# A change to a kernel

A Trainium2 kernel in raw Bass. Each change is traced through the code before it is run; then its result is given, and at the end why.

## The inputs

From the reference program:

~~~python
kernel_name = 'mk_hybrid_d1_jaxref_r8_b79f65'
~~~

The reference program's inputs, by name, type and shape:

~~~text
L0_attn_a_x: float32 [1, 2048, 128]
L0_attn_a_Wq: float32 [128, 128]
L0_attn_a_Wk: float32 [128, 128]
L0_attn_a_Wv: float32 [128, 128]
L0_attn_a_Wo: float32 [128, 128]
L0_attn_b_Wq: float32 [256, 128]
L0_attn_b_Wkv_down: float32 [64, 128]
L0_attn_b_Wk_up: float32 [256, 64]
L0_attn_b_Wv_up: float32 [256, 64]
L0_attn_b_Wo: float32 [128, 256]
L0_ffn_wi_w: float32 [512, 128]
L0_ffn_wo_w: float32 [128, 512]
L0_ffn_lora_As: float32 [8, 16, 128]
L0_ffn_lora_Bs: float32 [8, 512, 16]
L0_ffn_top_k_indices: int32 [2]
L0_ffn_top_k_values: float32 [2]
~~~

## The kernel

This version passes the check below.

~~~python
import numpy as np
import concourse.bass as bass
from concourse import mybir
from contextlib import ExitStack
def build(nc, x_in, a_wqT, a_wkT, a_wv, a_woT, b_wqT, b_wdT, b_wkT, b_wvT, b_woT,
          wiT, woT, lora_a, lora_bT, top_idx, top_val, row_expert, out):
    f32, f16, i32 = mybir.dt.float32, mybir.dt.float16, mybir.dt.int32
    ALU, ACT, AX = mybir.AluOpType, mybir.ActivationFunctionType, mybir.AxisListType.X
    ds = bass.ds
    P = 128
    N, D = x_in.shape
    TT = N // P
    BK = 512
    TB = BK // P
    NB = TT // TB
    EPS = 1e-5
    A_HEADS = 16
    AD = D // A_HEADS
    H, HD, LR = 8, 32, b_wdT.shape[1]
    HPG = 4
    HG = 2
    SCALE = float(HD) ** -0.5
    QC = 256
    NCH = N // QC
    QT = QC // P
    KB = N // P
    KP = KB // 2
    SK = 3 * HD
    STACK_DMAS = 16 * 4 * HPG, 16 * 6 * HPG
    MROW = 16 * 2
    SR = SK + 2
    U = 8
    KQ = KP // 2
    NM, NE = 4, 2
    F = wiT.shape[1]
    FT = F // P
    E2 = 2
    OF_FFN = 1, 3
    ER = lora_a.shape[0]
    ctx = ExitStack()
    with ctx:
        def sb(name, shape, dt=f32):
            return ctx.enter_context(nc.sbuf_tensor(name, shape, dt))
        def sem(name):
            return ctx.enter_context(nc.semaphore(name))
        x = sb("x", [P, TT, D])
        awq, awk, awv, awo = (sb(n, [P, D]) for n in ("awq", "awk", "awv", "awo"))
        bwq, bwd, bwk = sb("bwq", [P, H * HD]), sb("bwd", [P, LR]), sb("bwk", [LR, H * HD])
        bwv, bwo = sb("bwv", [LR, H * HD]), sb("bwo", [P, HG, D])
        wi, wo = sb("wi", [P, F]), sb("wo", [P, FT, D])
        la, lb = sb("la", [ER, D]), sb("lb", [ER, F])
        idx_i, rowx = sb("idx_i", [ER, E2], i32), sb("rowx", [ER, 1])
        tv = sb("tv", [P, E2])
        ident, zero16 = sb("ident", [P, P]), sb("zero16", [P, BK], f16)
        ones = sb("ones", [P, HD])
        idx_f, pick = sb("idx_f", [ER, E2]), sb("pick", [ER, E2])
        lbx = sb("lbx", [ER, E2, F])
        weff = sb("weff", [P, E2, F])
        wh, wl = sb("wh", [P, E2, F], f16), sb("wl", [P, E2, F], f16)
        stats, mean = sb("stats", [P, TT, 6]), sb("mean", [P, TT])
        std, rstd = sb("std", [P, TT]), sb("rstd", [P, TT])
        diff, shift = sb("diff", [P, TT]), sb("shift", [P, TT])
        wide = sb("wide", [P, 2, N])
        h = wide[:, 0, :].rearrange("p (t d) -> p t d", d=D)
        hT = wide[:, 1, :]
        hTh, hTl = (hT.bitcast(f16)[:, n * N:(n + 1) * N] for n in range(2))
        cmat, t1, zs = sb("cmat", [P, D]), sb("t1", [P, D]), sb("zs", [P, D])
        zmax, zsum, zrec = sb("zmax", [P, 1]), sb("zsum", [P, 1]), sb("zrec", [P, 1])
        ze, zn = sb("ze", [P, D]), sb("zn", [P, D])
        ntm, mix = sb("ntm", [P, D]), sb("mix", [P, D])
        work = sb("work", [P, (FT + 4) * BK])
        banks = work[:, :].rearrange("p (t n) -> p t n", n=BK)
        r, r0, r1 = banks[:, 0:FT, :], banks[:, FT:FT + 2, :], banks[:, FT + 2:FT + 4, :]
        latT = sb("latT", [LR, N])
        high, low = sb("high", [P, 2 * HG, N], f16), sb("low", [P, 2 * HG, N], f16)
        Qs, Ks = sb("Qs", [P, NCH, H, QC], f16), sb("Ks", [P, H, N], f16)
        V = sb("V", [P, KB, H * HD])
        vst = sb("vst", [P, HG, 2, P])
        prob = [half.rearrange("p (k h q) -> p k h q", k=2, q=QC)
                for half in (high[:, :, :].bitcast(f32).rearrange("p s n -> p (s n)"), work[:, :])]
        pair = low[:, :, :].bitcast(f32).rearrange("p s (h q) -> p (s h) q", q=QC).rearrange("p (k h) q -> p k h q", k=2)
        mpart, mcol = sb("mpart", [P, H, U]), sb("mcol", [P, H * QT])
        mh, ml = sb("mh", [H * QT, P], f16), sb("ml", [H * QT, P], f16)
        oraw, osum, orec = sb("oraw", [P, BK]), sb("osum", [P, BK]), sb("orec", [P, BK])
        lst = oraw[0:LR, 0:2 * P]
        oT = wide
        ps = ctx.enter_context(nc.psum_tensor("ps", [P, 8, BK], f32))
        MB0, EB0, OB, SB = 0, NM, NM + NE, NM + NE + 1
        VB = OB
        HB0, YB = 4, 0
        s_in = [sem(f"s_in{b}") for b in range(NB)]
        s_wa, s_wf, s_wb, s_out = (sem(n) for n in ("s_wa", "s_wf", "s_wb", "s_out"))
        s_gp, s_dv, s_shift = sem("s_gp"), sem("s_dv"), sem("s_shift")
        s_const, s_pick, s_weffp, s_weff = sem("s_const"), sem("s_pick"), sem("s_weffp"), sem("s_weff")
        s_st, s_ve = sem("s_st"), sem("s_ve")
        s_std, s_h, s_tr, s_hT = sem("s_std"), sem("s_h"), sem("s_tr"), sem("s_hT")
        s_hTh, s_wh, s_wsplit = sem("s_hTh"), sem("s_wh"), sem("s_wsplit")
        s_ap, s_az, s_am = sem("s_ap"), sem("s_az"), sem("s_am")
        s_ze, s_mask = sem("s_ze"), sem("s_mask")
        s_mixp, s_x1 = sem("s_mixp"), sem("s_x1")
        s_hid, s_r0, s_r1, s_r, s_dn, s_xf = (sem(n) for n in ("s_hid", "s_r0", "s_r1", "s_r", "s_dn", "s_xf"))
        s_lat, s_latc, s_qk, s_hi, s_lo, s_lst, s_vp, s_vc = (sem(n) for n in ("s_lat", "s_latc", "s_qk", "s_hi", "s_lo", "s_lst", "s_vp", "s_vc"))
        s_stack, s_lows, s_ones = [sem(f"s_stack{g}") for g in range(HG)], sem("s_lows"), sem("s_ones")
        s_sm, s_maxed, s_mcol, s_mT, s_mneg, s_mrow = (sem(n) for n in ("s_sm", "s_maxed", "s_mcol", "s_mT", "s_mneg", "s_mrow"))
        s_se, s_p, s_pv, s_vst = (sem(n) for n in ("s_se", "s_p", "s_pv", "s_vst"))
        s_pair = [sem(f"s_pair{g}") for g in range(HG)]
        s_quad, s_sum = [sem(f"s_quad{g}") for g in range(HG)], [sem(f"s_sum{g}") for g in range(HG)]
        s_oraw, s_osum, s_orec, s_oT = (sem(n) for n in ("s_oraw", "s_osum", "s_orec", "s_oT"))
        s_norm = sem("s_norm")
        s_wop, s_x3 = sem("s_wop"), sem("s_x3")
        block = ctx.enter_context(nc.Block())
        K_HIGH, K_LOW, Q_HIGH, Q_LOW = (0, 2), 1, (0, 1), 2
        def stack_of(n, row, hd):
            rows = slice(row * HD, (row + 1) * HD)
            return Qs[rows, :, hd, :] if n else Ks[rows, hd, :]
        def sum_of_pair(engine, q, odd, g):
            engine.wait_ge(s_p, q * 2 * U + (odd * U + NE + 4 * g + 4))
            hs = slice(g * HPG, (g + 1) * HPG)
            engine.tensor_tensor(pair[:, odd, hs, :], prob[odd][:, 0, hs, :], prob[odd][:, 1, hs, :],
                                 ALU.add).then_inc(s_pair[g], 1)
        def sum_of_four(engine, q, g):
            engine.wait_ge(s_pair[g], q * 2 + 4)
            hs = slice(g * HPG, (g + 1) * HPG)
            engine.tensor_tensor(pair[:, 1, hs, :], pair[:, 0, hs, :], pair[:, 1, hs, :], ALU.add).then_inc(s_quad[g], 1)
        nat = lambda t: t.rearrange("(t p) d -> p t d", p=P)
        @block.sync
        def _(sp):
            for b in range(NB):
                sp.dma_start(x[:, b * TB:(b + 1) * TB, :], nat(x_in)[:, b * TB:(b + 1) * TB, :]).then_inc(s_in[b], 16)
            for dst, src in ((awk, a_wkT), (awq, a_wqT), (awv, a_wv), (awo, a_woT)):
                sp.dma_start(dst[:, :], src).then_inc(s_wa, 16)
            for dst, src in ((bwq, b_wqT), (bwd, b_wdT), (bwk, b_wkT), (bwv, b_wvT)):
                sp.dma_start(dst[:, :], src).then_inc(s_wb, 16)
            sp.dma_start(bwo[:, :, :], b_woT.rearrange("(g p) d -> p g d", p=P)).then_inc(s_wb, 16)
            for g in range(HG):
                for n, (stack, rows) in enumerate(((Ks, K_HIGH), (Qs, Q_HIGH))):
                    slot = 2 * g + n
                    sp.wait_ge(s_hi, NB * (slot + 1))
                    for hh in range(HPG):
                        for row in rows:
                            dst = stack_of(n, row, HPG * g + hh)
                            src = high[hh * HD:(hh + 1) * HD, slot, :]
                            if n:
                                src = src.rearrange("r (c q) -> r c q", q=QC)
                            sp.dma_start(dst, src).then_inc(s_stack[g], 16)
            for n in range(2):
                slot = 2 + n
                sp.wait_ge(s_lo, NB * (slot + 1))
                for hh in range(HPG):
                    src = low[hh * HD:(hh + 1) * HD, slot, :]
                    if n:
                        src = src.rearrange("r (c q) -> r c q", q=QC)
                    sp.dma_start(stack_of(n, Q_LOW if n else K_LOW, HPG + hh), src).then_inc(s_stack[1], 16)
            def max_rows(chunk):
                sp.wait_ge(s_mneg, 2 * chunk + 2)
                for row, part in ((SK, mh), (SK + 1, ml)):
                    dst = Qs[row:row + 1, ds(chunk, 1), :, :].rearrange("o c h q -> o (c h q)")
                    sp.dma_start(dst, part[:, :]).then_inc(s_mrow, 16)
            max_rows(0)
            with sp.Fori(0, NCH - 1) as c:
                max_rows(c + 1)
            for b in range(NB):
                sp.wait_ge(s_xf, NB + b + 2)
                sp.dma_start(nat(out)[:, b * TB:(b + 1) * TB, :], x[:, b * TB:(b + 1) * TB, :]).then_inc(s_out, 16)
            sp.wait_ge(s_out, 16 * NB)
        @block.gpsimd
        def _(gp):
            gp.memset(ident[:, :], 0.0).then_inc(s_gp, 1)
            gp.wait_ge(s_gp, 1)
            gp.affine_select(out=ident[:, :], in_=ident[:, :], compare_op=ALU.not_equal, fill=1.0,
                             base=0, pattern=[[-1, P]], channel_multiplier=1).then_inc(s_const, 1)
            gp.memset(ones[:, :], 1.0).then_inc(s_const, 1)
            gp.memset(zero16[:, :], 0.0).then_inc(s_const, 1)
            gp.wait_ge(s_const, 3)
            gp.memset(Ks[SK:SR, :, :], 1.0).then_inc(s_ones, 1)
            gp.wait_ge(s_ones, 1)
            gp.wait_ge(s_az, 3)
            blocks = zs[:, :].rearrange("p (b j) -> p b j", j=AD)
            gp.affine_select(out=blocks, in_=blocks, compare_op=ALU.is_ge, fill=-1e30, base=0,
                             pattern=[[-AD, A_HEADS], [0, AD]], channel_multiplier=1).then_inc(s_gp, 1)
            gp.wait_ge(s_gp, 2)
            gp.affine_select(out=blocks, in_=blocks, compare_op=ALU.is_ge, fill=-1e30, base=AD - 1,
                             pattern=[[AD, A_HEADS], [0, AD]], channel_multiplier=-1).then_inc(s_mask, 1)
            gp.wait_ge(s_weff, E2)
            gp.tensor_copy(wh[:, :, :], weff[:, :, :]).then_inc(s_wh, 1)
            gp.wait_ge(s_wh, 1)
            gp.tensor_tensor(wl[:, :, :], weff[:, :, :], wh[:, :, :], ALU.subtract).then_inc(s_wsplit, 1)
            gp.wait_ge(s_lows, 2)
            gp.wait_ge(s_stack[1], STACK_DMAS[1])
            for g in range(HG):
                gp.sem_inc(s_pair[g], 2)
                gp.sem_inc(s_quad[g], 1)
            def of_both(q):
                gp.wait_ge(s_quad[0], q + 1)
                sum_of_pair(gp, q, 0, 0)
                gp.wait_ge(s_quad[1], q + 1)
                sum_of_pair(gp, q, 0, 1)
                gp.wait_ge(s_sum[0], q + 1)
                sum_of_pair(gp, q, 1, 0)
                gp.wait_ge(s_sum[1], q + 1)
                sum_of_pair(gp, q, 1, 1)
                sum_of_four(gp, q, 0)
            with gp.Fori(0, (NCH - 1) * KQ) as q:
                of_both(q)
            with gp.Fori((NCH - 1) * KQ, NCH * KQ) as q:
                gp.wait_ge(s_quad[0], q + 1)
                sum_of_pair(gp, q, 0, 0)
                gp.wait_ge(s_sum[0], q + 1)
                sum_of_pair(gp, q, 1, 0)
                sum_of_four(gp, q, 0)
        @block.scalar
        def _(act):
            for dst, src in ((la, lora_a), (lb, lora_bT), (wi, wiT)):
                act.dma_start(dst[:, :], src).then_inc(s_wf, 16)
            act.dma_start(wo[:, :, :], woT.rearrange("(t p) d -> p t d", p=P)).then_inc(s_wf, 16)
            act.dma_start(rowx[:, :], row_expert).then_inc(s_wf, 16)
            act.dma_start(idx_i[:, :], top_idx.partition_broadcast(ER)).then_inc(s_wf, 16)
            act.dma_start(tv[:, :], top_val.partition_broadcast(P)).then_inc(s_wf, 16)
            def ln(k):
                act.wait_ge(s_ve, k + 1)
                act.activation(std[:, :], std[:, :], ACT.Sqrt).then_inc(s_std, 1)
                act.wait_ge(s_shift, k + 1)
                for t in range(TT // 2, TT):
                    act.activation(h[:, t, :], x[:, t, :], ACT.Identity, bias=shift[:, t:t + 1],
                                   scale=rstd[:, t:t + 1]).then_inc(s_norm, 1)
                if k in OF_FFN:
                    for b in range(NB):
                        act.wait_ge(s_tr, NB * k + b + 1)
                        act.copy(hTh[:, b * BK:(b + 1) * BK], ps[:, b, :]).then_inc(s_hTh, 1)
                    return
                for b in range(NB // 2, NB):
                    act.wait_ge(s_tr, NB * k + b + 1)
                    act.wait_ge(s_hT, NB * k + b)
                    act.copy(hT[:, b * BK:(b + 1) * BK], ps[:, b, :]).then_inc(s_hT, 1)
            def ffn(k):
                with act.Fori(0, NB) as c:
                    for ft in range(FT):
                        act.wait_ge(s_hid, c * FT + (k * NB * FT + ft + 1))
                        act.wait_ge(s_r, c * FT + (k * NB * FT + ft + 1))
                        act.activation(r0[:, ft % 2, :], ps[:, HB0 + 2 * (ft % 2), :], ACT.Relu).then_inc(s_r0, 1)
            ln(0)
            act.wait_ge(s_am, 1)
            act.activation(ze[:, :], zs[:, :], ACT.Exp, bias=zmax[:, :], accum_out=zsum[:, :]).then_inc(s_ze, 1)
            ln(1)
            ffn(0)
            ln(2)
            for b in range(NB):
                act.wait_ge(s_lat, b + 1)
                act.copy(latT[:, b * BK:(b + 1) * BK], ps[0:LR, 4 + b, :]).then_inc(s_latc, 1)
            for n in range(2 * HG * NB):
                act.wait_ge(s_qk, n + 1)
                act.copy(high[:, n // NB, (n % NB) * BK:(n % NB + 1) * BK], ps[:, n % 4, :]).then_inc(s_hi, 1)
            with act.Fori(0, KP) as n:
                act.wait_ge(s_vp, n + 1)
                act.copy(lst, latT[:, ds(n * 2 * P, 2 * P)]).then_inc(s_lst, 1)
                act.wait_ge(s_vp, n + 2)
                act.copy(V[:, ds(n * 2, 2), :].rearrange("p a b -> p (a b)"), ps[:, VB, :]).then_inc(s_vc, 1)
            act.sem_inc(s_p, NE)
            act.preload_act_table(ACT.Exp)
            def exponentials(chunk, p, odd, between={}):
                n = chunk * KP + p
                for u in range(U):
                    g, k, hp = u // 4, (u // 2) % 2, u % 2
                    if u % 4 == 0:
                        act.wait_ge(s_pair[g], n + 1)
                    if u % 2 == 0:
                        act.wait_ge(s_pv, n * 4 + (2 * g + k + 1))
                    if u % 4 == 2:
                        act.wait_ge(s_pv, n * 4 + (2 * g + 6))
                        act.copy(vst[:, g, :, :], V[:, ds(p * 2, 2), g * P:(g + 1) * P]).then_inc(s_vst, 1)
                    act.wait_ge(s_se, n * U + (u + 1))
                    hs = slice(HPG * g + 2 * hp, HPG * g + 2 * hp + 2)
                    act.activation(prob[odd][:, k, hs, :].rearrange("p a b -> p (a b)"), ps[:, EB0 + u % NE, :],
                                   ACT.Exp, scale=SCALE).then_inc(s_p, 1)
                    if u in between:
                        between[u]()
            def take_values(chunk):
                act.wait_ge(s_pv, chunk * KP * 4 + (KP * 4 + 8))
                act.wait_ge(s_oT, chunk * HG + HG)
                act.copy(oraw[:, :], ps[:, OB, :]).then_inc(s_oraw, 1)
            def take_sums(chunk):
                for g in range(HG):
                    act.wait_ge(s_sum[g], chunk * KQ + (KQ + 1))
                act.wait_ge(s_orec, chunk * U + 1)
                act.copy(osum[:, :], ps[:, SB, :]).then_inc(s_osum, 1)
            def chunk_of(c):
                with act.Fori(0, KQ - 1) as i:
                    exponentials(c, i * 2 + 1, 1)
                    exponentials(c, i * 2 + 2, 0)
                exponentials(c, KP - 1, 1)
            exponentials(0, 0, 0)
            with act.Fori(0, NCH - 1) as c:
                chunk_of(c)
                exponentials(c + 1, 0, 0, {2: lambda: take_values(c), 7: lambda: take_sums(c)})
            chunk_of(NCH - 1)
            take_sums(NCH - 1)
            take_values(NCH - 1)
            ln(3)
            ffn(1)
        @block.vector
        def _(dve):
            chain = [0]
            def link(ins):
                chain[0] += 1
                ins.then_inc(s_dv, 1)
                dve.wait_ge(s_dv, chain[0])
            def statistics(b):
                for j in range(TB):
                    t = ds(b * TB + j, 1)
                    dve.bn_stats(stats[:, t, :], x[:, t, :]).then_inc(s_st, 1)
            def ln(k):
                dve.wait_ge(s_st, TT * (k + 1))
                even, odd = stats[:, :, 1], stats[:, :, 4]
                dve.tensor_tensor(mean[:, :], even, odd, ALU.add).then_inc(s_dv, 1)
                dve.tensor_tensor(std[:, :], stats[:, :, 2], stats[:, :, 5], ALU.add).then_inc(s_dv, 1)
                chain[0] += 2
                link(dve.tensor_tensor(diff[:, :], even, odd, ALU.subtract))
                dve.tensor_scalar(mean[:, :], mean[:, :], 0.5, None, ALU.mult).then_inc(s_dv, 1)
                chain[0] += 1
                link(dve.tensor_tensor(diff[:, :], diff[:, :], diff[:, :], ALU.mult))
                link(dve.scalar_tensor_tensor(std[:, :], diff[:, :], D / 4.0, std[:, :], ALU.mult, ALU.add))
                dve.tensor_scalar(std[:, :], std[:, :], 1.0 / D, EPS, ALU.mult, ALU.add).then_inc(s_ve, 1)
                dve.wait_ge(s_std, k + 1)
                link(dve.reciprocal(rstd[:, :], std[:, :]))
                dve.scalar_tensor_tensor(shift[:, :], mean[:, :], -1.0, rstd[:, :], ALU.mult, ALU.mult).then_inc(s_shift, 1)
                for t in range(TT // 2):
                    dve.tensor_scalar(h[:, t, :], x[:, t, :], mean[:, t:t + 1], rstd[:, t:t + 1],
                                      ALU.subtract, ALU.mult).then_inc(s_h, 1)
                if k in OF_FFN:
                    for b in range(NB):
                        dve.wait_ge(s_hTh, OF_FFN.index(k) * NB + b + 1)
                        cols = slice(b * BK, (b + 1) * BK)
                        dve.tensor_tensor(hTl[:, cols], ps[:, b, :], hTh[:, cols], ALU.subtract).then_inc(s_hT, 1)
                    return
                for b in range(NB // 2):
                    dve.wait_ge(s_tr, NB * k + b + 1)
                    dve.tensor_copy(hT[:, b * BK:(b + 1) * BK], ps[:, b, :]).then_inc(s_hT, 1)
            def ffn(k):
                def mix_experts(c, ft):
                    n = c * FT + (k * NB * FT + ft)
                    dve.wait_ge(s_hid, n + 1)
                    dve.tensor_scalar(r1[:, ft % 2, :], ps[:, HB0 + 2 * (ft % 2) + 1, :], 0.0, tv[:, 1:2],
                                      ALU.max, ALU.mult).then_inc(s_r1, 1)
                    dve.wait_ge(s_r1, n + 1)
                    dve.wait_ge(s_r0, n + 1)
                    dve.wait_ge(s_dn, n + 1)
                    dve.scalar_tensor_tensor(r[:, ft, :], r0[:, ft % 2, :], tv[:, 0:1], r1[:, ft % 2, :],
                                             ALU.mult, ALU.add).then_inc(s_r, 1)
                def add_result(c):
                    dve.wait_ge(s_dn, c * FT + (k * NB * FT + 2 * FT))
                    xs = x[:, ds(c * TB, TB), :].rearrange("p a b -> p (a b)")
                    dve.tensor_tensor(xs, ps[:, YB, :], xs, ALU.add).then_inc(s_xf, 1)
                    if k == 0:
                        dve.wait_ge(s_xf, c + 2)
                        statistics(c)
                mix_experts(0, 0)
                with dve.Fori(0, NB - 1) as c:
                    for ft in range(1, FT):
                        mix_experts(c, ft)
                    mix_experts(c + 1, 0)
                    add_result(c)
                for ft in range(1, FT):
                    mix_experts(NB - 1, ft)
                add_result(NB - 1)
            for b in range(NB):
                dve.wait_ge(s_in[b], 16)
                statistics(b)
            ln(0)
            dve.wait_ge(s_wf, 16 * 7)
            link(dve.tensor_copy(idx_f[:, :], idx_i[:, :]))
            link(dve.tensor_scalar(pick[:, :], idx_f[:, :], rowx[:, 0:1], None, ALU.is_equal))
            for e in range(E2):
                dve.tensor_scalar(lbx[:, e, :], lb[:, :], pick[:, e:e + 1], None, ALU.mult).then_inc(s_pick, 1)
            for n, dst in enumerate((cmat, t1)):
                dve.wait_ge(s_ap, n + 1)
                dve.tensor_copy(dst[:, :], ps[:, 4 + n, 0:D]).then_inc(s_az, 1)
            dve.wait_ge(s_ap, 3)
            dve.tensor_scalar(zs[:, :], ps[:, 4, 0:D], float(AD) ** -0.5, None, ALU.mult).then_inc(s_az, 1)
            for e in range(E2):
                dve.wait_ge(s_weffp, e + 1)
                dve.tensor_tensor(weff[:, e, :], ps[:, 6 + e, :], wi[:, :], ALU.add).then_inc(s_weff, 1)
            dve.wait_ge(s_mask, 1)
            link(dve.reduce_max(zrec[:, :], zs[:, :], axis=AX))
            dve.tensor_scalar(zmax[:, :], zrec[:, :], -1.0, None, ALU.mult).then_inc(s_am, 1)
            dve.wait_ge(s_ze, 1)
            dve.wait_ge(s_am, 1)
            link(dve.reciprocal(zrec[:, :], zsum[:, :]))
            dve.tensor_scalar(zn[:, :], ze[:, :], zrec[:, 0:1], None, ALU.mult).then_inc(s_az, 1)
            for n, (dst, bank) in enumerate(((ntm, 5), (mix, 4))):
                dve.wait_ge(s_ap, n + 4)
                dve.tensor_copy(dst[:, :], ps[:, bank, 0:D]).then_inc(s_az, 1)
            for b in range(NB):
                dve.wait_ge(s_mixp, b + 1)
                xs = x[:, b * TB:(b + 1) * TB, :].rearrange("p a b -> p (a b)")
                dve.tensor_tensor(xs, ps[:, b, :], xs, ALU.add).then_inc(s_x1, 1)
                dve.wait_ge(s_x1, b + 1)
                statistics(b)
            dve.sem_inc(s_r, 2)
            ln(1)
            ffn(0)
            ln(2)
            for n in range(2 * HG * NB):
                cols = slice((n % NB) * BK, (n % NB + 1) * BK)
                dve.wait_ge(s_hi, n + 1)
                dve.tensor_tensor(low[:, n // NB, cols], ps[:, n % 4, :], high[:, n // NB, cols],
                                  ALU.subtract).then_inc(s_lo, 1)
                if n % NB == NB - 1 and n < 2 * NB:
                    slot = n // NB
                    of_q = slot % 2
                    dve.wait_ge(s_lo, n + 1)
                    for hh in range(HPG):
                        dst = stack_of(of_q, Q_LOW if of_q else K_LOW, hh)
                        src = low[hh * HD:(hh + 1) * HD, slot, :]
                        if of_q:
                            src = src.rearrange("r (c q) -> r c q", q=QC)
                        last = dve.tensor_copy(dst, src)
                    last.then_inc(s_lows, 1)
            dve.sem_inc(s_maxed, NM)
            dve.sem_inc(s_oT, HG)
            dve.sem_inc(s_orec, 1)
            def maxima(chunk, hd, units=range(U)):
                for u in units:
                    dve.wait_ge(s_sm, chunk * H * U + (hd * U + (u + 1)))
                    dve.reduce_max(mpart[:, ds(hd, 1), u:u + 1], ps[:, MB0 + u % NM, :], axis=AX).then_inc(s_maxed, 1)
            def maxima_and_sum(chunk, hd, q):
                maxima(chunk, hd, range(0, 5))
                sum_of_four(dve, q, 1)
                maxima(chunk, hd, range(5, U))
            def columns(chunk):
                dve.wait_ge(s_maxed, chunk * H * U + (H * U + NM))
                dve.reduce_max(mcol[:, :], mpart[:, :, :].rearrange("p h (t j) -> p (h t) j", t=QT),
                               axis=AX).then_inc(s_mcol, 1)
                dve.wait_ge(s_mcol, chunk + 1)
            def split(chunk):
                dve.wait_ge(s_mT, chunk + 1)
                dve.wait_ge(s_mrow, chunk * MROW)
                mT = ps[0:H * QT, MB0 + 2 % NM, 0:P]
                dve.tensor_scalar(mh[:, :], mT, -1.0, None, ALU.mult).then_inc(s_mneg, 1)
                dve.wait_ge(s_mneg, chunk * 2 + 1)
                dve.scalar_tensor_tensor(ml[:, :], mT, -1.0, mh[:, :], ALU.mult, ALU.subtract).then_inc(s_mneg, 1)
            RP = BK // U
            def reciprocals(chunk, piece):
                dve.wait_ge(s_osum, chunk + 2)
                dve.wait_ge(s_oT, chunk * HG + HG)
                dve.reciprocal(orec[:, ds(piece * RP, RP)], osum[:, ds(piece * RP, RP)]).then_inc(s_orec, 1)
            def normalise(chunk):
                dve.wait_ge(s_oraw, chunk + 2)
                dve.wait_ge(s_orec, chunk * U + (U + 1))
                for g in range(HG):
                    dve.tensor_tensor(oT[:, g, ds(chunk * QC, QC)], oraw[:, g * QC:(g + 1) * QC],
                                      orec[:, g * QC:(g + 1) * QC], ALU.mult).then_inc(s_oT, 1)
            def with_maxima(c, of_last):
                with dve.Fori(0, KQ - 1) as i:
                    maxima(c + 1, i * 2 + 2)
                    if of_last:
                        reciprocals(c - 1, i * 2)
                    maxima_and_sum(c + 1, i * 2 + 3, c * KQ + i)
                    if of_last:
                        reciprocals(c - 1, i * 2 + 1)
                columns(c + 1)
                maxima(c + 2, 0, range(0, 2))
                split(c + 1)
                if of_last:
                    reciprocals(c - 1, U - 2)
                    reciprocals(c - 1, U - 1)
                maxima(c + 2, 0, range(2, U))
                if of_last:
                    normalise(c - 1)
                maxima_and_sum(c + 2, 1, c * KQ + (KQ - 1))
            with dve.Fori(0, H) as hd:
                maxima(0, hd)
            columns(0)
            maxima(1, 0, range(0, 2))
            split(0)
            maxima(1, 0, range(2, U))
            maxima(1, 1)
            with_maxima(0, False)
            with dve.Fori(1, NCH - 1) as c:
                with_maxima(c, True)
            with dve.Fori(0, KQ) as i:
                q = i + (NCH - 1) * KQ
                dve.wait_ge(s_quad[1], q + 1)
                sum_of_pair(dve, q, 0, 1)
                reciprocals(NCH - 2, i * 2)
                dve.wait_ge(s_sum[1], q + 1)
                sum_of_pair(dve, q, 1, 1)
                sum_of_four(dve, q, 1)
                reciprocals(NCH - 2, i * 2 + 1)
            normalise(NCH - 2)
            for piece in range(U):
                reciprocals(NCH - 1, piece)
            normalise(NCH - 1)
            for b in range(NB):
                dve.wait_ge(s_wop, b + 1)
                xs = x[:, b * TB:(b + 1) * TB, :].rearrange("p a b -> p (a b)")
                dve.tensor_tensor(xs, ps[:, b, :], xs, ALU.add).then_inc(s_x3, 1)
                dve.wait_ge(s_x3, b + 1)
                statistics(b)
            ln(3)
            ffn(1)
        @block.tensor
        def _(pe):
            mm = pe.matmul
            def transposed(k, then=None):
                for b in range(NB):
                    half = NB // 2
                    if b < half:
                        pe.wait_ge(s_h, TT // 2 * k + (b + 1) * TB)
                    else:
                        pe.wait_ge(s_norm, TT // 2 * k + (b - half + 1) * TB)
                    for t in range(TB):
                        last = pe.transpose(ps[:, b, t * P:(t + 1) * P], h[:, b * TB + t, :], ident[:, :])
                    last.then_inc(s_tr, 1)
                    if then:
                        then(b)
            def ffn(k):
                def hidden(c, ft):
                    pe.wait_ge(s_hT, c + (k * 2 * NB + NB + 1))
                    pe.wait_ge(s_r, c * FT + (k * NB * FT + ft + 1))
                    for e in range(E2):
                        for n, (w, h16) in enumerate(((wh, hTh), (wh, hTl), (wl, hTh))):
                            last = mm(ps[:, HB0 + 2 * (ft % 2) + e, :], w[:, e, ft * P:(ft + 1) * P],
                                      h16[:, ds(c * BK, BK)], start=(n == 0), stop=(n == 2))
                    last.then_inc(s_hid, 1)
                def down(c, ft):
                    pe.wait_ge(s_r, c * FT + (k * NB * FT + ft + 3))
                    if ft == 0:
                        pe.wait_ge(s_xf, c + (k * NB + 1))
                    for t in range(TB):
                        last = mm(ps[:, YB, t * P:(t + 1) * P], r[:, ft, t * P:(t + 1) * P], wo[:, ft, :],
                                  start=(ft == 0 and t == 0), stop=(ft == FT - 1), skip_group_check=True)
                    last.then_inc(s_dn, 1)
                def chunk(c, more):
                    for ft in range(1, FT):
                        hidden(c, ft)
                        down(c, ft - 1)
                    if more:
                        hidden(c + 1, 0)
                    down(c, FT - 1)
                hidden(0, 0)
                with pe.Fori(0, NB - 1) as c:
                    chunk(c, True)
                chunk(NB - 1, False)
            pe.wait_ge(s_const, 3)
            def lora(e):
                pe.wait_ge(s_pick, e + 1)
                mm(ps[:, 6 + e, :], la[:, :], lbx[:, e, :], start=True, stop=True).then_inc(s_weffp, 1)
            def gram(b):
                for t in range(b * TB, (b + 1) * TB):
                    last = mm(ps[:, 4, 0:D], h[:, t, :], h[:, t, :], start=(t == 0), stop=(t == TT - 1))
                if b == NB - 1:
                    last.then_inc(s_ap, 1)
            transposed(0, gram)
            pe.wait_ge(s_wa, 64)
            pe.wait_ge(s_az, 1)
            mm(ps[:, 5, 0:D], cmat[:, :], awk[:, :], start=True, stop=True).then_inc(s_ap, 1)
            lora(0)
            pe.wait_ge(s_az, 2)
            mm(ps[:, 4, 0:D], t1[:, :], awq[:, :], start=True, stop=True).then_inc(s_ap, 1)
            lora(1)
            pe.wait_ge(s_az, 4)
            mm(ps[:, 5, 0:D], zn[:, :], awv[:, :], start=True, stop=True).then_inc(s_ap, 1)
            pe.wait_ge(s_az, 5)
            mm(ps[:, 4, 0:D], ntm[:, :], awo[:, :], start=True, stop=True).then_inc(s_ap, 1)
            pe.wait_ge(s_az, 6)
            pe.wait_ge(s_hT, NB)
            for b in range(NB):
                for t in range(b * TB, (b + 1) * TB):
                    last = mm(ps[:, b, (t % TB) * P:(t % TB + 1) * P], hT[:, t * P:(t + 1) * P], mix[:, :],
                              start=True, stop=True)
                last.then_inc(s_mixp, 1)
            pe.wait_ge(s_x1, NB)
            pe.sem_inc(s_dn, FT)
            pe.wait_ge(s_wsplit, 1)
            pe.sem_inc(s_xf, 1)
            transposed(1)
            ffn(0)
            pe.wait_ge(s_xf, NB + 1)
            transposed(2)
            pe.wait_ge(s_hT, 3 * NB)
            pe.wait_ge(s_wb, 16 * 5)
            for b in range(NB):
                mm(ps[0:LR, 4 + b, :], bwd[:, :], hT[:, b * BK:(b + 1) * BK], start=True, stop=True).then_inc(s_lat, 1)
            pe.wait_ge(s_latc, NB)
            for n in range(2 * HG * NB):
                slot, b = n // NB, n % NB
                g, of_q = slot // 2, slot % 2
                w, rhs = (bwq, hT) if of_q else (bwk, latT)
                if n >= 4:
                    pe.wait_ge(s_lo, n - 3)
                mm(ps[:, n % 4, :], w[:, g * P:(g + 1) * P], rhs[:, b * BK:(b + 1) * BK],
                   start=True, stop=True).then_inc(s_qk, 1)
            pe.wait_ge(s_lo, 2 * HG * NB)
            pe.sem_inc(s_pv, 8)
            for g in range(HG):
                pe.sem_inc(s_sum[g], 1)
            pe.sem_inc(s_oraw, 1)
            pe.sem_inc(s_osum, 1)
            def score_max(chunk, hd, u):
                t, j = u // 4, u % 4
                pe.wait_ge(s_maxed, chunk * H * U + (hd * U + (u + 1)))
                at = chunk if isinstance(chunk, int) else chunk % NCH
                mm(ps[:, MB0 + u % NM, :], Qs[0:SK, ds(at, 1), ds(hd, 1), t * P:(t + 1) * P],
                   Ks[0:SK, ds(hd, 1), j * BK:(j + 1) * BK], start=True, stop=True).then_inc(s_sm, 1)
            def max_transpose(chunk):
                pe.wait_ge(s_mcol, chunk + 1)
                pe.wait_ge(s_maxed, chunk * H * U + (H * U + 3))
                pe.transpose(ps[0:H * QT, MB0 + 2 % NM, 0:P], mcol[:, :], ident[:, :]).then_inc(s_mT, 1)
            def score_exp(chunk, p, u):
                g, k, hp = u // 4, (u // 2) % 2, u % 2
                pe.wait_ge(s_p, (chunk * KP + p) * U + (u + 1))
                for a in range(2):
                    hd = HPG * g + 2 * hp + a
                    last = mm(ps[:, EB0 + u % NE, a * QC:(a + 1) * QC], Ks[0:SR, hd, ds(p * 2 * P + k * P, P)],
                              Qs[0:SR, ds(chunk, 1), hd, :], start=True, stop=True)
                last.then_inc(s_se, 1)
            def weigh(n, odd, g, k):
                if k == 0:
                    pe.wait_ge(s_vst, n * HG + (g + 1))
                pe.wait_ge(s_p, n * U + (NE + 4 * g + 2 * k + 2))
                for j in range(HPG):
                    last = mm(ps[j * HD:(j + 1) * HD, OB, g * QC:(g + 1) * QC], vst[:, g, k, j * HD:(j + 1) * HD],
                              prob[odd][:, k, HPG * g + j, :], start=False, stop=True, skip_group_check=True)
                last.then_inc(s_pv, 1)
            def total(q, g):
                pe.wait_ge(s_quad[g], q + 2)
                for j in range(HPG):
                    last = mm(ps[j * HD:(j + 1) * HD, SB, g * QC:(g + 1) * QC], ones[:, :],
                              pair[:, 1, HPG * g + j, :], start=False, stop=True, skip_group_check=True)
                last.then_inc(s_sum[g], 1)
            def clear(bank):
                mm(ps[:, bank, :], zero16[:, 0:P], zero16[:, :], start=True, stop=True)
            def first(chunk, head_of, rest):
                n, odd = chunk * KP, 0
                pe.wait_ge(s_mrow, chunk * MROW + MROW)
                for u in range(U):
                    score_max(*head_of, u)
                    score_exp(chunk, 0, u)
                    if rest and u == 1:
                        weigh(n - 1, 1 - odd, 1, 1)
                    if u == 4:
                        pe.wait_ge(s_oraw, chunk + 1)
                        clear(OB)
                    if u == 5:
                        weigh(n, 0, 0, 0)
                    if rest and u == 6:
                        total(chunk * KQ - 1, 0)
                if rest:
                    total(chunk * KQ - 1, 1)
                weigh(n, 0, 0, 1)
                weigh(n, 0, 1, 0)
            def first_four(chunk, heads=(None, None)):
                pair_of_blocks(chunk, 1, 1, heads[0])
                pe.wait_ge(s_osum, chunk + 1)
                clear(SB)
                pair_of_blocks(chunk, 2, 0, heads[1], q=chunk * KQ)
            ALL, WITH_TRANSPOSE = [[u] for u in range(U)], [[0], [1], [], [], [2], [3], [4, 5], [6, 7]]
            def pair_of_blocks(chunk, p, odd, head_of=None, transpose=False, q=None):
                n = chunk * KP + p
                for u in range(U):
                    if transpose and u == 2:
                        max_transpose(chunk + 1)
                    if transpose and u == 4:
                        pe.wait_ge(s_mneg, chunk * 2 + 4)
                    if head_of:
                        for v in (WITH_TRANSPOSE if transpose else ALL)[u]:
                            score_max(*head_of, v)
                    score_exp(chunk, p, u)
                    if u == 1:
                        weigh(n - 1, 1 - odd, 1, 1)
                    if u == 3:
                        weigh(n, odd, 0, 0)
                    if u == 5:
                        weigh(n, odd, 0, 1)
                    if u == 6 and q is not None:
                        total(q, 0)
                    if u == 7:
                        weigh(n, odd, 1, 0)
                    if u == 7 and q is not None:
                        total(q, 1)
            def values(n, k):
                if k == 0:
                    pe.wait_ge(s_lst, n + 1)
                    pe.wait_ge(s_vc, n + 1)
                last = mm(ps[:, VB, k * H * HD:(k + 1) * H * HD], lst[:, k * P:(k + 1) * P], bwv[:, :],
                          start=True, stop=True)
                if k:
                    last.then_inc(s_vp, 1)
            pe.sem_inc(s_vc, 1)
            pe.sem_inc(s_vp, 1)
            for g in range(HG):
                pe.wait_ge(s_stack[g], STACK_DMAS[g])
                pe.wait_ge(s_lows, 2)
                with pe.Fori(g * HPG, (g + 1) * HPG) as hd:
                    for u in range(U):
                        score_max(0, hd, u)
                        if u == 2 or u == 6:
                            values(hd, u // 4)
            pe.wait_ge(s_vc, KP + 1)
            for u in range(U):
                if u == 2:
                    max_transpose(0)
                    pe.wait_ge(s_mneg, 2)
                score_max(1, 0, u)
            first(0, (1, 1), False)
            with pe.Fori(0, NCH - 1) as c:
                first_four(c, ((c + 1, 2), (c + 1, 3)))
                with pe.Fori(1, KQ - 1) as i:
                    pair_of_blocks(c, i * 2 + 1, 1, (c + 1, i * 2 + 2))
                    pair_of_blocks(c, i * 2 + 2, 0, (c + 1, i * 2 + 3), q=c * KQ + i)
                pair_of_blocks(c, KP - 1, 1, (c + 2, 0), True)
                first(c + 1, (c + 2, 1), True)
            first_four(NCH - 1)
            with pe.Fori(1, KQ - 1) as i:
                pair_of_blocks(NCH - 1, i * 2 + 1, 1)
                pair_of_blocks(NCH - 1, i * 2 + 2, 0, q=i + (NCH - 1) * KQ)
            pair_of_blocks(NCH - 1, KP - 1, 1)
            weigh(NCH * KP - 1, 1, 1, 1)
            total(NCH * KQ - 1, 0)
            total(NCH * KQ - 1, 1)
            pe.wait_ge(s_maxed, (NCH * H + 2) * U + NM)
            for b in range(NB):
                pe.wait_ge(s_oT, HG * ((b + 1) * BK // QC + 1))
                for t in range(b * TB, (b + 1) * TB):
                    for g in range(HG):
                        last = mm(ps[:, b, (t % TB) * P:(t % TB + 1) * P], oT[:, g, t * P:(t + 1) * P], bwo[:, g, :],
                                  start=(g == 0), stop=(g == HG - 1))
                last.then_inc(s_wop, 1)
            transposed(3)
            ffn(1)
def kernel(**inputs):
    import concourse.bacc as bacc
    from concourse.bass_utils import run_bass_kernel_spmd
    a = {k: np.asarray(v) for k, v in inputs.items()}
    T = lambda v: np.ascontiguousarray(v.T)
    x = a["L0_attn_a_x"]
    experts, rank, d = a["L0_ffn_lora_As"].shape
    f = a["L0_ffn_lora_Bs"].shape[1]
    arrays = {
        "x_in": np.ascontiguousarray(x.reshape(-1, d)),
        "a_wqT": T(a["L0_attn_a_Wq"]), "a_wkT": T(a["L0_attn_a_Wk"]),
        "a_wv": np.ascontiguousarray(a["L0_attn_a_Wv"]), "a_woT": T(a["L0_attn_a_Wo"]),
        "b_wqT": T(a["L0_attn_b_Wq"]), "b_wdT": T(a["L0_attn_b_Wkv_down"]),
        "b_wkT": T(a["L0_attn_b_Wk_up"]), "b_wvT": T(a["L0_attn_b_Wv_up"]), "b_woT": T(a["L0_attn_b_Wo"]),
        "wiT": T(a["L0_ffn_wi_w"]), "woT": T(a["L0_ffn_wo_w"]),
        "lora_a": np.ascontiguousarray(a["L0_ffn_lora_As"].reshape(experts * rank, d)),
        "lora_bT": np.ascontiguousarray(a["L0_ffn_lora_Bs"].transpose(0, 2, 1).reshape(experts * rank, f)),
        "top_idx": np.ascontiguousarray(a["L0_ffn_top_k_indices"]),
        "top_val": np.ascontiguousarray(a["L0_ffn_top_k_values"]),
        "row_expert": np.repeat(np.arange(experts, dtype=np.float32), rank)[:, None],
    }
    nc = bacc.Bacc("TRN2", target_bir_lowering=False, num_devices=1)
    aps = [nc.dram_tensor(k, v.shape, mybir.dt.from_np(v.dtype), kind="ExternalInput").ap() for k, v in arrays.items()]
    out = nc.dram_tensor("out", arrays["x_in"].shape, mybir.dt.float32, kind="ExternalOutput").ap()
    build(nc, *aps, out)
    r = run_bass_kernel_spmd(nc, [arrays], core_ids=[0])
    return r.results[0]["out"].reshape(x.shape)
~~~

## The check

Each version is built for the chip and then run in the instruction-level simulator with its race detector on. The run must end, and the outputs must be finite and agree with the reference within bounds. A version can fail by a data race, a semaphore race, a deadlock, NaN or inf, wrong values, a read of memory that it has not written, or a refusal by the build. The simulator fills memory that was never written with NaN and refuses most reads of bytes that still belong to an earlier tile.

## Change 1, to the kernel above

~~~diff
--- before.py
+++ after.py
@@ -87,7 +87,7 @@
         ps = ctx.enter_context(nc.psum_tensor("ps", [P, 8, BK], f32))
         MB0, EB0, OB, SB = 0, NM, NM + NE, NM + NE + 1
         VB = OB
-        HB0, YB = 4, 0
+        HB, YB = (2, 4, 6, 4), 0
         s_in = [sem(f"s_in{b}") for b in range(NB)]
         s_wa, s_wf, s_wb, s_out = (sem(n) for n in ("s_wa", "s_wf", "s_wb", "s_out"))
         s_gp, s_dv, s_shift = sem("s_gp"), sem("s_dv"), sem("s_shift")
@@ -236,8 +236,8 @@
                 with act.Fori(0, NB) as c:
                     for ft in range(FT):
                         act.wait_ge(s_hid, c * FT + (k * NB * FT + ft + 1))
-                        act.wait_ge(s_r, c * FT + (k * NB * FT + ft + 1))
-                        act.activation(r0[:, ft % 2, :], ps[:, HB0 + 2 * (ft % 2), :], ACT.Relu).then_inc(s_r0, 1)
+                        act.wait_ge(s_r, c * FT + (k * NB * FT + ft + 3))
+                        act.activation(r0[:, ft % 2, :], ps[:, HB[ft], :], ACT.Relu).then_inc(s_r0, 1)
             ln(0)
             act.wait_ge(s_am, 1)
             act.activation(ze[:, :], zs[:, :], ACT.Exp, bias=zmax[:, :], accum_out=zsum[:, :]).then_inc(s_ze, 1)
@@ -304,8 +304,8 @@
                 chain[0] += 1
                 ins.then_inc(s_dv, 1)
                 dve.wait_ge(s_dv, chain[0])
-            def statistics(b):
-                for j in range(TB):
+            def statistics(b, tiles=range(TB)):
+                for j in tiles:
                     t = ds(b * TB + j, 1)
                     dve.bn_stats(stats[:, t, :], x[:, t, :]).then_inc(s_st, 1)
             def ln(k):
@@ -339,7 +339,7 @@
                 def mix_experts(c, ft):
                     n = c * FT + (k * NB * FT + ft)
                     dve.wait_ge(s_hid, n + 1)
-                    dve.tensor_scalar(r1[:, ft % 2, :], ps[:, HB0 + 2 * (ft % 2) + 1, :], 0.0, tv[:, 1:2],
+                    dve.tensor_scalar(r1[:, ft % 2, :], ps[:, HB[ft] + 1, :], 0.0, tv[:, 1:2],
                                       ALU.max, ALU.mult).then_inc(s_r1, 1)
                     dve.wait_ge(s_r1, n + 1)
                     dve.wait_ge(s_r0, n + 1)
@@ -350,18 +350,23 @@
                     dve.wait_ge(s_dn, c * FT + (k * NB * FT + 2 * FT))
                     xs = x[:, ds(c * TB, TB), :].rearrange("p a b -> p (a b)")
                     dve.tensor_tensor(xs, ps[:, YB, :], xs, ALU.add).then_inc(s_xf, 1)
-                    if k == 0:
-                        dve.wait_ge(s_xf, c + 2)
-                        statistics(c)
-                mix_experts(0, 0)
-                with dve.Fori(0, NB - 1) as c:
+                def tokens(c, first=False, last=False):
                     for ft in range(1, FT):
                         mix_experts(c, ft)
-                    mix_experts(c + 1, 0)
+                        if k == 0 and not first and ft < 3:
+                            dve.wait_ge(s_xf, c + 1)
+                            statistics(c - 1, range(2 * ft - 2, 2 * ft))
+                    if not last:
+                        mix_experts(c + 1, 0)
                     add_result(c)
-                for ft in range(1, FT):
-                    mix_experts(NB - 1, ft)
-                add_result(NB - 1)
+                mix_experts(0, 0)
+                tokens(0, first=True)
+                with dve.Fori(1, NB - 1) as c:
+                    tokens(c)
+                tokens(NB - 1, last=True)
+                if k == 0:
+                    dve.wait_ge(s_xf, NB + 1)
+                    statistics(NB - 1)
             for b in range(NB):
                 dve.wait_ge(s_in[b], 16)
                 statistics(b)
@@ -395,7 +400,7 @@
                 dve.tensor_tensor(xs, ps[:, b, :], xs, ALU.add).then_inc(s_x1, 1)
                 dve.wait_ge(s_x1, b + 1)
                 statistics(b)
-            dve.sem_inc(s_r, 2)
+            dve.sem_inc(s_r, 4)
             ln(1)
             ffn(0)
             ln(2)
@@ -516,14 +521,16 @@
             def ffn(k):
                 def hidden(c, ft):
                     pe.wait_ge(s_hT, c + (k * 2 * NB + NB + 1))
-                    pe.wait_ge(s_r, c * FT + (k * NB * FT + ft + 1))
+                    if ft == 2:
+                        pe.wait_ge(s_hT, (k * 2 + 2) * NB)
+                    pe.wait_ge(s_r, c * FT + (k * NB * FT + ft + (3 if ft % 2 else 1)))
                     for e in range(E2):
                         for n, (w, h16) in enumerate(((wh, hTh), (wh, hTl), (wl, hTh))):
-                            last = mm(ps[:, HB0 + 2 * (ft % 2) + e, :], w[:, e, ft * P:(ft + 1) * P],
+                            last = mm(ps[:, HB[ft] + e, :], w[:, e, ft * P:(ft + 1) * P],
                                       h16[:, ds(c * BK, BK)], start=(n == 0), stop=(n == 2))
                     last.then_inc(s_hid, 1)
                 def down(c, ft):
-                    pe.wait_ge(s_r, c * FT + (k * NB * FT + ft + 3))
+                    pe.wait_ge(s_r, c * FT + (k * NB * FT + ft + 5))
                     if ft == 0:
                         pe.wait_ge(s_xf, c + (k * NB + 1))
                     for t in range(TB):
~~~

### Trace

1. The diff in order.
- `HB0` goes; `HB, YB = (2, 4, 6, 4), 0` gives a PSUM bank pair per `ft`.
- ACT `ffn`: the wait on `s_r` rises by 2, and the read bank is `HB[ft]`.
- DVE `statistics` gains a `tiles` argument.
- `mix_experts` reads `HB[ft] + 1`.
- The DVE `ffn` loop becomes `tokens`; statistics of block c-1 move between the mixes of block c.
- The `s_r` seed goes from 2 to 4.
- PE `hidden`: an added wait on `s_hT` at `ft == 2`, `s_r` offset 3 for odd and 1 for even `ft`, bank `HB[ft]`.
- PE `down`: `s_r` offset 5.

2. Sizes. `weff[:, e, :]` adds `ps[:, 6 + e, :]` (512 wide) to `wi` of width F, so F = 512 and FT = 4. `score_max` takes `j` of 0..3 in blocks of 512 keys, and `latT` uses banks `4 + b`, so N = 2048, NB = 4, TB = 4, TT = 16. `HB` has four entries for FT = 4; the highest bank is 6 + 1 = 7, in range.

3. Seed arithmetic for `s_r`. With seed 4, the count is 4 + (mixes finished). Let n = c*4 + k*16 + ft. ACT waits n+3, so n-1 mixes are finished, indices 0..n-2; slot `ft % 2` of `r0` was last read by mix n-2. Closed. `down` waits n+5, so mix n is finished and `r[:, ft, :]` is written. Closed. For k=1 the offset 16 equals the 16 mixes of k=0, so the counts continue.

4. Reuse of hidden banks within `ffn`. The order is 2, 4, 6, 4, 2, ... Odd `ft` (bank 4) was last used at n-2; the wait n+3 has mix n-2 finished. That mix follows the DVE read of bank 5 and waits `s_r0 >= n'+1`, so the ACT read of bank 4 is done as well. Even `ft` (banks 2 or 6) was last used at n-4; the wait n+1 has mixes up to n-4 finished. Closed for steady state.

5. Does the loop hang? `hidden(0,0)` needs `s_r` 1, `hidden(0,1)` needs 4, both met by the seed. `down(0,0)` needs 5, after mix 0. `hidden(0,2)` needs 3, `hidden(0,3)` needs 6, so mix 1. Mix 1 needs `s_hid` 2, already given. The middle trip c=1: `hidden(1,0)` n=4 needs 5, issued before `down(0,3)`, which needs mix 3. Mix n waits `s_dn >= n+1` with seed 4, so `down` n-4 only; for mix 4 that is `down(0,0)`, issued earlier. `add_result(0)` waits `s_dn` 8 = 4 + 4 downs, and `down(0,3)` waits for mix 3 alone. No cycle.

6. Statistics. `tokens(c)` waits `s_xf >= c+1`; seed 1 plus c additions gives c+1 after block c-1. At ft=1 tiles 0,1 and at ft=2 tiles 2,3 are taken. c=1..3 covers blocks 0..2, and block 3 follows `s_xf` 5. That makes 16 increments on `s_st`, as `ln(2)` expects (48). No write to those `x` blocks intervenes, since `add_result(c)` writes block c. Closed.

7. What held banks 2 and 3 before `ffn`? `transposed(k, ...)` writes `ps[:, b, t * P:(t + 1) * P]` for b = 0..3, so banks 0 to 3. For k in `OF_FFN`, ACT reads them by `act.copy(hTh[...], ps[:, b, :])` and DVE by `dve.tensor_tensor(hTl[:, cols], ps[:, b, :], hTh[:, cols], ALU.subtract).then_inc(s_hT, 1)`. The former hidden banks 4 to 7 never met these reads; banks 2 and 3 now do.

8. Question: is `hidden(0,0)`, which writes banks 2 and 3, held until block 2 and 3 are read? Its waits are `s_hT >= c + (k*2*NB + NB + 1)`, that is 5 for k=0, and `s_r >= 1`, met by the seed of 4 made before `ln(1)`. `ln(0)` leaves `s_hT` at 4 (two from DVE, two from ACT). `ln(1)` raises it by one per DVE subtraction in the order b = 0, 1, 2, 3. So 5 means only that b=0 is subtracted. DVE still has to read banks 2 and 3, and the wait says nothing of the ACT copies of b=2 and b=3.

9. Could another wait supply that order? `if ft == 2: pe.wait_ge(s_hT, (k * 2 + 2) * NB)` waits for 8, all four subtractions, which is what banks 2 and 3 need. It stands at ft=2, whose bank pair is 6 and 7, where no transpose lies. On the PE queue it comes after `hidden(0,0)`, `hidden(0,1)` and `down(0,0)`. `s_wsplit` and `s_xf` are met before `transposed(1)` begins. Nothing remains in `hidden(0,0)` itself.

10. The overlap by hand: DVE finishes block 0 and increments `s_hT` to 5. ACT is copying a later block and DVE turns to b=1. PE starts six fp16 matmuls of 512 columns into banks 2 and 3, the first with `start=True`. DVE's reads of `ps[:, 2, :]` and `ps[:, 3, :]` are still to come, on all 128 partitions, with no semaphore between. The Trainium skill's PSUM page says two engines on one bank and quadrant at once are not arbitrated but raise a collision. The transposed data would also be overwritten before `hTl` is formed.

11. The same for k=1: `hidden(0,0)` waits 13, while `ln(3)` starts from 12; again one subtraction only. `down(0,0)` on bank 0 needs mix 0, which follows all of `ln` on DVE, so bank 0 closes.

12. Forecast. The counts, the statistics and progress hold. The unordered PE write to banks 2 and 3 against ACT and DVE reads exists on every schedule, first in `ffn(0)`. Wrong values would follow from the same lines, but the race detector should meet the unordered access first.

Verdict before the run: it fails with a data race (chance of passing: 3 in 100).

### Result

The version failed with a data race.

~~~text
PsumBankConflict: PSUM bank conflict (core 0): PE WRITE(ps) and the earlier Activation READ(ps) both use PSUM bank 2, partitions 0-31, and nothing orders them: the earlier instruction is Activation instruction #31 and engine PE is only synchronized with Activation instructions through #29.
Prior Instruction I-291 : ACT TensorCopy wait:S[s_tr]>=7 out=[dt.float16@wide_set+5120:[[8192, 128], [1, 512]]] in=[dt.float32@ps_set+1024:[[4096, 128], [1, 512]]]  update:S[s_hTh]++1
Current Instruction I-2450 :  PE Matmult wait:S[s_r]>=1 out=[dt.float32@ps_set+1024:[[4096, 128], [1, 512]]] in=[dt.float16@wide_set+4096:[[8192, 128], [1, 512]], dt.float16@wh_set:[[1024, 128], [1, 128]]] start_tensor_calc=True stop_tensor_calc=False tile_size=(128, 128) tile_position=(0, 0) 
~~~

## Trying a fix

Steps 8 to 10 found it: I-2450 is `hidden(0, 0)` in bank 2, and I-291 (wait `s_tr` 7) is the copy of b=2. `HB` pairs `ft` 0 with that bank; the wait at `ft == 2` guards it. Swapping pairs matches them, keeping the early start.

~~~diff
--- before.py
+++ after.py
@@ -88,5 +88,5 @@
         MB0, EB0, OB, SB = 0, NM, NM + NE, NM + NE + 1
         VB = OB
-        HB, YB = (2, 4, 6, 4), 0
+        HB, YB = (6, 4, 2, 4), 0
         s_in = [sem(f"s_in{b}") for b in range(NB)]
         s_wa, s_wf, s_wb, s_out = (sem(n) for n in ("s_wa", "s_wf", "s_wb", "s_out"))
~~~

Banks 2 and 3 are then first written at `ft == 2`, after `s_hT` 8 or 16: four subtractions, each behind its ACT copy. Banks 6 and 7 at `ft == 0` are free after `s_wsplit`, and later after `s_oT`. Reuse distances stay at four and two, so the counts hold. Before `transposed(2)`, `s_xf` 5 follows every mix. The remaining risk is the reuse of `r1` by even mixes, ordered on DVE by the wait on `s_r1`. Chance of passing: 92 in 100.

The patched version passed the check.

The run confirms in the simulator, with its race detector, that the patch cures the fault; it was not run on a chip. Nothing of the change is given up: the seed, offsets and statistics order stay, and `hidden(0, 0)` still starts after one subtraction. The one line serves both calls of `ffn`, so no other place needs mending. The reuse of `r1` passed only as part of this whole.

## Why change 1 failed

The rule is the checker's: two engines that use one PSUM bank on the same 32-partition quadrant must be ordered, here by a wait or a chain of waits that covers the earlier use. The Trainium skill's PSUM page agrees: the hardware does not arbitrate, so a chip is open to `PSUM_COLLISION` and lost data. Before the change, `HB0 = 4` kept the hidden results in banks 4 to 7, away from every transposed block.

The trace in hindsight. Step 8 decided it, by recounting `s_hT` and noting that the wait "says nothing of the ACT copies of b=2 and b=3"; step 9 rightly found the wait for 8 placed at the wrong `ft`.

Step 5 mislabels one trip: `hidden(1, 0)` is issued inside `chunk(0, True)`, so c is 0 there, not 1. Its order and count are right.

By step 11's argument `down(0, 0)` also follows all four subtractions, and it precedes `hidden(0, 2)` on the PE queue. The patched version therefore has a second guard for banks 2 and 3 beside the wait at `ft == 2`.

The DVE reads and the k=1 case follow from the same lines, but no run showed them failing. The patched version keeps the same `s_r` seed, offsets and statistics order, so its pass supports the closures of steps 3, 5 and 6 in the simulator. It changes the order of the banks in step 4 but keeps the reuse distances.

To carry over. When a change moves a matmul's output to other PSUM banks, list which other engines last used those banks and check that the waits before the first use there cover all those uses. Here the wait for the first block covered only that block's bank.
